# A change to a kernel

A Trainium2 kernel in raw Bass. Each change is traced through the code before it is run; then its result is given, and at the end why.

## The inputs

From the reference program:

~~~python
kernel_name = 'mk_seq_preln_d2_jaxref_r8_ab8d63'
~~~

The reference program's inputs, by name, type and shape:

~~~text
L0_attn_x: float32 [1, 1024, 256]
L0_attn_Wq: float32 [256, 256]
L0_attn_Wk: float32 [256, 256]
L0_attn_Wv: float32 [256, 256]
L0_attn_Wo: float32 [256, 256]
L0_ffn_w_gate_up: float32 [2048, 256]
L0_ffn_w_down: float32 [256, 1024]
L1_attn_wq: float32 [256, 2048]
L1_attn_wk: float32 [256, 512]
L1_attn_wv: float32 [256, 512]
L1_attn_wo: float32 [2048, 256]
L1_ffn_w_fc: float32 [1024, 256]
L1_ffn_w_proj: float32 [256, 1024]
~~~

## The kernel

This version passes the check below. Parts that the changes do not touch are left out, as marked.

~~~python
from contextlib import ExitStack
import concourse.bass as bass
from concourse import mybir
F32 = mybir.dt.float32
F32R = mybir.dt.float32r
F16 = mybir.dt.float16
BF16 = mybir.dt.bfloat16
ALU = mybir.AluOpType
ACT = mybir.ActivationFunctionType
AX = mybir.AxisListType
P = 128
BANK = 512
LN_EPS = 1e-5
BIT_EPS = 1e-6
Q_B = 128.0
MASKED = -1e30
def transformer_program(nc, x_in, wq_a, wk_a, wv_a, wo_a, w_gate_up, w_down,
                        wq_b, wk_b, wv_b, wo_b, w_fc, w_proj, cos_in, sin_in, out):
    T, C = x_in.shape[1], x_in.shape[2]
    NT = T // P
    KC = C // P
    F = w_down.shape[1]
    NF = F // P
    HEAD = 64
    NG = wk_b.shape[1] // HEAD
# ... lines 26 to 33 left out
    identf = sb("identf", 24, [P], F32)
# ... lines 35 to 53 left out
    wgu_nat = sb("wgu_nat", 64, [2 * NF, C], F32)
    wguT_hi = sb("wguT_hi", 80, [KC, 2 * F], F32R)
    wguT_lo = sb("wguT_lo", 96, [KC, 2 * F], F32R)
    wdnT_hi = sb("wdnT_hi", 112, [NF, C], F32R)
    wdnT_lo = sb("wdnT_lo", 120, [NF, C], F32R)
    silu = sb("silu", 128, [2, BANK], F32)
    h32 = sb("h32", 132, [3, BANK], F32)
    hT_hi = sb("hT_hi", 138, [2 * NF, BANK], F32R)
    hT_lo = sb("hT_lo", 170, [2 * NF, BANK], F32R)
    wfc_nat = sb("wfc_nat", 64, [NF, C], F32)
# ... lines 64 to 66 left out
    fcT = sb("fcT", 96.5, [NF, KC, P], F16)
    pjT = sb("pjT", 100.5, [KC, NF, P], F16)
# ... lines 69 to 76 left out
    KQ = 5 * HEAD
# ... lines 78 to 104 left out
    zT_hi = sb("zT_hi", 154, [2, NF, P], F16)
    zT_lo = sb("zT_lo", 158, [2, NF, P], F16)
# ... lines 107 to 129 left out
    with ExitStack() as ctx:
        PS = ctx.enter_context(nc.psum_tensor("PS", [P, 8 * BANK], F32))
        def bank(b, n=1):
            return PS[:, b * BANK:(b + n) * BANK]
# ... lines 134 to 179 left out
        roped_raw, rope_mul, rope_added = sem("roped_raw"), sem("rope_mul"), sem("rope_added")
        qkT_done, qk_hi_done, qk_lo_done = sem("qkT_done"), sem("qk_hi_done"), sem("qk_lo_done")
        scores_done, nmax_done, exp_done = sem("scores_done"), sem("nmax_done"), sem("exp_done")
        p_hi_done, p_lo_done = sem("p_hi_done"), sem("p_lo_done")
        pT_hi_landed = [sem(f"pT_hi_landed{b}") for b in range(3)]
        pT_lo_landed = [sem(f"pT_lo_landed{b}") for b in range(3)]
        pv_done, recip_done, norm_done = sem("pv_done"), sem("recip_done"), sem("norm_done")
        oT_done, oT_hi_done, oT_lo_done = sem("oT_done"), sem("oT_hi_done"), sem("oT_lo_done")
        wo_done = sem("wo_done")
        bit_step = sem("bit_step")
        y_centred, y_done = sem("y_centred"), sem("y_done")
        y_mean_done, gelu_scale_done, z_factor_done = sem("y_mean_done"), sem("gelu_scale_done"), sem("z_factor_done")
        fc_done, gelu_done = sem("fc_done"), sem("gelu_done")
        z_mean_done, z_centred, z_squares_done = sem("z_mean_done"), sem("z_centred"), sem("z_squares_done")
        z_var_done, z_rstd_done, z_done = sem("z_var_done"), sem("z_rstd_done"), sem("z_done")
        zT_done, zT_hi_done, zT_lo_done = sem("zT_done"), sem("zT_hi_done"), sem("zT_lo_done")
        pj_done, result_done = sem("pj_done"), sem("result_done")
        x_dram = x_in.rearrange("a (i p) c -> p (a i) c", p=P)
        out_dram = out.rearrange("a (i p) c -> p (a i) c", p=P)
        def rows(w):
            return w.rearrange("(c p) n -> p c n", p=P)
        STEPS = 8 * NG
        PV_LAG = 3
        def of_step(G):
            g, n = G // 8, G % 8
            if g == NG - 1:
                return g, n, n // 2 % 2, 2 * (n // 4) + n % 2
            return g, n, n // 4, n % 4
# ... lines 208 to 213 stand in the diff
            n = 2 * blocks(G, 0)
            return slice(n, 18) if part else slice(0, n)
        RAMP_JOBS = {0: ("", "v6", "v7"), 1: ("q1t0", "q1t1", "r0"), 2: ("r1", "r2", ""), 3: ("r3", "r4", ""),
                     4: ("kt0", "r5", "r6"), 5: ("", "r7", ""), 6: ("kt1", "q0t0", "q0t1"), 7: ("ot0", "", "ot1")}
        JOBS = {0: ("q1t0", "q1t1", "r0"), 1: ("r1", "r2", "ot2"), 2: ("r3", "r4", ""), 3: ("ot3", "r5", "r6"),
                4: ("kt0", "wo0", "r7"), 5: ("", "wo1", "kt1"), 6: ("q0t0", "wo2", "q0t1"), 7: ("ot0", "wo3", "ot1")}
        LAST_JOBS = {0: ("q1t0", "q1t1", ""), 1: ("", "", "ot2"), 2: ("", "", ""), 3: ("ot3", "wo1", ""),
                     4: ("wo2", "", ""), 5: ("ot0", "wo0", ""), 6: ("wo3", "", ""), 7: ("ot1", "po1", "po2")}
        LAST_WO = (1, 2, 0, 3)
        TAIL_TILES = (2, 3, 4, 5, 0, 1, 6, 7)
        def wo_count(gg, j):
            return 4 * gg + (LAST_WO.index(j) if gg >= NG - 2 else j) + 1
        def owner(G, name):
            g = G // 8
            if name[:2] == "wo" or name in ("ot2", "ot3"):
                return g - 1
            return g if name[:2] in ("ot", "q1", "po") or name[:1] == "v" else g + 1
        def job(G, slot):
            if not 0 <= G < STEPS:
                return ""
            name = (RAMP_JOBS if G < 8 else LAST_JOBS if G >= STEPS - 8 else JOBS)[G % 8][slot]
            return name if name and 0 <= owner(G, name) < NG else ""
        RING = []
        for G in range(STEPS):
            RING += [(G, job(G, 0))] if job(G, 0) else []
            RING += [(G, "pv")] if G >= PV_LAG else []
            RING += [(G, job(G, slot)) for slot in (1, 2) if job(G, slot)]
        RING += [(STEPS, "pv"), (STEPS + 1, "pv"), (STEPS, "ot2"), (STEPS + 2, "pv"), (STEPS + 2, "ot3"),
                 (STEPS + 2, "po0"), (STEPS + 2, "po3")] + [(STEPS + 3, f"pj{t}") for t in range(NT)]
        def side_bank(G, name):
            return 6 + RING.index((G, name)) % 2
# ... lines 245 to 247 left out
        HALVES = [slice(0, BANK), slice(BANK, 2 * BANK)]
# ... lines 249 to 268 left out
        def _(sp):
# ... lines 270 to 273 left out
            for j in range(2):
                sp.dma_start(wgu_nat[:, NF * j:NF * (j + 1), :],
                             rows(w_gate_up)[:, NF * j:NF * (j + 1), :]).then_inc(wgu_landed[j], 16)
# ... lines 277 to 290 left out
            sp.wait_ge(gate_up_done, 2 * NF)
            sp.dma_start(fcT[:].rearrange("p b q n -> p (b q) n"), tern[:, 0, :], transpose=True)\
              .then_inc(ternT_landed, 16)
            sp.dma_start(pjT[:].rearrange("p c i n -> p (c i) n"), tern[:, 1, :], transpose=True)\
# ... lines 295 to 304 left out
            for G in range(STEPS):
# ... lines 306 to 315 left out
        def _(pool):
            nc.gpsimd.memset(identf[:], 0.0).then_inc(const_step, 1)
            nc.gpsimd.memset(scratch[:], 0.0).then_inc(const_step, 1)
            pool.wait_ge(const_step, 2)
            nc.gpsimd.affine_select(out=identf[:], in_=identf[:], compare_op=ALU.not_equal, fill=1.0, base=0,
# ... lines 321 to 335 left out
            nc.gpsimd.tensor_copy(picked[:], identf[:])
# ... lines 337 to 346 left out
            def h_low(n):
                pool.wait_ge(h_hi_done, n + 1)
                nc.gpsimd.tensor_tensor(hT_lo[:, n, :], h32[:, n % 3, :], hT_hi[:, n, :].bitcast(F32),
                                        ALU.subtract).then_inc(h_lo_done, 1)
            for n in range(2 * NF):
# ... lines 352 to 354 left out
            def split_wkq_low(g):
                pool.wait_ge(wkq_hi_done, g + 1)
                nc.gpsimd.tensor_tensor(wkq_lo[:], wkq_nat[:], wkq_hi[:].bitcast(F32),
                                        ALU.subtract).then_inc(wkq_split, 1)
            def split_wo_low(g):
                pool.wait_ge(wo_hi_done, g + 1)
                k = g // (NG - 1)
                nc.gpsimd.tensor_tensor(wo_lo[k][:], wo_nat[k][:], wo_hi[k][:].bitcast(F32),
                                        ALU.subtract).then_inc(wo_split, 1)
# ... lines 364 to 373 left out
            def p_low(G, part):
                sl = part_cols(G, part)
                cols = slice(sl.start * P, sl.stop * P)
# ... lines 377 to 379 left out
                nc.gpsimd.tensor_tensor(p16_lo[G % 2][:, cols], probs[G % 2][:, cols], p16_hi[G % 2][:, cols],
                                        ALU.subtract).then_inc(p_lo_done, 1)
            pool.wait_ge(gate_up_done, 2 * NF)
# ... lines 383 to 389 left out
            for G in range(STEPS):
# ... lines 391 to 409 left out
            def y_centre(t):
                pool.wait_ge(moments_done, 3 * NT + t + 1)
                nc.gpsimd.tensor_scalar(y[:, t, :], x[:, TAIL_TILES[t], :], mean_of(3, t), None,
                                        ALU.subtract).then_inc(y_centred, 1)
            def z_mean(t):
                pool.wait_ge(gelu_done, t + 1)
                nc.gpsimd.tensor_scalar(bit[:, 9, t:t + 1], bit[:, 8, t:t + 1], -1.0 / F, None,
                                        ALU.mult).then_inc(z_mean_done, 1)
# ... lines 418 to 445 left out
        def _(act):
            def x_high(st, hf, c, b):
                act.wait_ge(xT_done, 4 * st + 2 * hf + c + 1)
                dst = (yT_hi if st == 3 else xnT_hi)[:, c, hf * BANK:(hf + 1) * BANK]
                nc.scalar.copy(dst, bank(b)).then_inc(xT_hi_done, 1)
            def w_high(k):
# ... lines 452 to 454 left out
                nc.scalar.copy(dst, src).then_inc(wT_hi_done, 1)
            act.wait_ge(chain_pe, 1)
            nc.scalar.copy(gram[:, 0, :], bank(0)[:, 0:C]).then_inc(chain_act, 1)
# ... lines 458 to 460 left out
            nc.scalar.copy(gram_wk[:, 0, :], bank(2)[:, 0:C]).then_inc(chain_act, 1)
            act.wait_ge(wvT_done, 1)
            nc.scalar.copy(wvT_a[:], bank(6).rearrange("p (c n) -> p c n", c=KC)).then_inc(wvT_kept, 1)
# ... lines 464 to 473 left out
            nc.scalar.copy(attn_wo[:, 0, :], bank(2)[:, 0:C]).then_inc(chain_act, 1)
# ... lines 475 to 477 left out
            nc.scalar.copy(mix_hi[:], two_chunks(0)).then_inc(chain_act, 1)
# ... lines 479 to 483 left out
            for n in range(2 * NF):
# ... lines 485 to 501 left out
                if n == 9:
                    act.wait_ge(wv_landed, 16)
                    nc.scalar.copy(wv_hi[:], wv_nat[:]).then_inc(wv_hi_done, 1)
                if n == 10:
                    act.wait_ge(csT_done, 1)
                    nc.scalar.copy(cs[:].rearrange("p t n -> p (t n)"), bank(6, 2)).then_inc(cs_kept, 1)
# ... lines 508 to 521 left out
            def split_wkq_high(g):
# ... lines 523 to 525 left out
                nc.scalar.copy(wkq_hi[:], wkq_nat[:]).then_inc(wkq_hi_done, 1)
            def split_wo_high(g):
                if g == NG - 1:
                    act.wait_ge(wo_last_landed, 16)
                    act.wait_ge(roped_raw, NT * NG)
                    nc.scalar.copy(wo_hi[1][:], wo_nat[1][:]).then_inc(wo_hi_done, 1)
# ... lines 532 to 535 left out
                nc.scalar.copy(wo_hi[0][:], wo_nat[0][:]).then_inc(wo_hi_done, 1)
# ... lines 537 to 541 left out
            def qk_high(which, par, half, b, index):
                act.wait_ge(qkT_done, index + 1)
                if which == "k":
                    nc.scalar.copy(k_hi[par][:, HALVES[half]], bank(b)).then_inc(qk_hi_done, 1)
                else:
                    nc.scalar.mul(q_hi[par][:, HALVES[half]], bank(b), Q_SCALE).then_inc(qk_hi_done, 1)
            def oT_high(gg, m, b):
                act.wait_ge(oT_done, 4 * gg + m + 1)
                nc.scalar.copy(o_cols(oT_hi, gg, m), bank(b).rearrange("p (a n) -> p a n", a=2)).then_inc(oT_hi_done, 1)
            def side(G, slot):
                name = job(G, slot)
                if name[:2] in ("q1", "q0"):
                    qk_high("q", int(name[1]), int(name[-1]), side_bank(G, name), qk_index(G, name))
                elif name[:2] == "kt":
                    qk_high("k", owner(G, name) % 2, int(name[-1]), side_bank(G, name), qk_index(G, name))
                elif name[:2] == "ot":
                    oT_high(owner(G, name), int(name[-1]), side_bank(G, name))
                elif name[:1] == "v":
                    v_high(int(name[-1]))
# ... lines 561 to 570 left out
            def p_high(G, part):
                sl = part_cols(G, part)
                cols = slice(sl.start * P, sl.stop * P)
# ... lines 574 to 576 left out
                nc.scalar.copy(p16_hi[G % 2][:, cols], probs[G % 2][:, cols]).then_inc(p_hi_done, 1)
# ... lines 578 to 595 left out
            for G in range(STEPS):
                g, n, p, r = of_step(G)
                side(G, 0)
                if G:
                    p_high(G - 1, 1)
                exp_unit(G, 0)
                exp_unit(G, 1)
                side(G, 1)
                exp_unit(G, 2)
                exp_unit(G, 3)
                side(G, 2)
                p_high(G, 0)
                if n == 5 and g + 2 < NG:
                    split_wkq_high(g + 2)
                if n == 0 and g + 2 < NG:
                    load_wkq(g + 2)
                if n == (0 if g == NG - 1 else 4):
                    load_wo(g)
                if n == (1 if g == NG - 1 else 2) and g:
                    split_wo_high(g - 1)
                if n == 3 and g == NG - 1:
                    split_wo_high(g)
            p_high(STEPS - 1, 1)
            act.wait_ge(moments_done, 3 * NT + 4)
            nc.scalar.activation(y_nmean, moments[:, 3, 0:8:2], ACT.Identity, scale=-1.0).then_inc(y_mean_done, 1)
            act.wait_ge(y_mean_done, 1)
            for t in range(4):
                nc.scalar.activation(y[:, t, :], x[:, TAIL_TILES[t], :], ACT.Identity,
                                     bias=y_nmean[:, t:t + 1]).then_inc(y_centred, 1)
# ... lines 625 to 631 stand in the diff
                if t >= 2:
                    act.wait_ge(z_squares_done, t - 1)
                nc.scalar.activation(gelu[:, t % 2, :], bank(2 * (t % 2), 2), ACT.Gelu, scale=bit[:, 3, t:t + 1],
                                     accum_out=bit[:, 8, t:t + 1]).then_inc(gelu_done, 1)
            def centre(t):
                act.wait_ge(z_mean_done, t + 1)
                if t >= 2:
                    act.wait_ge(zT_done, t - 1)
                nc.scalar.activation(z[:, t % 2, :], gelu[:, t % 2, :], ACT.Identity,
                                     bias=bit[:, 9, t:t + 1]).then_inc(z_centred, 1)
            def squares(t):
                if t:
                    act.wait_ge(z_squares_done, t)
                nc.scalar.activation(square[:], gelu[:, t % 2, :], ACT.Square, bias=bit[:, 9, t:t + 1],
                                     accum_out=bit[:, 10, t:t + 1]).then_inc(z_squares_done, 1)
            for c in range(KC):
                x_high(3, 0, c, 4 + c)
            oT_high(NG - 1, 2, side_bank(STEPS, "ot2"))
            gelu_of(0)
            centre(0)
            oT_high(NG - 1, 3, side_bank(STEPS + 2, "ot3"))
            squares(0)
            gelu_of(1)
            centre(1)
            squares(1)
            z_high(0)
            gelu_of(2)
            centre(2)
            gelu_of(3)
# ... lines 661 to 674 stand in the diff
                nc.vector.bn_stats(stats[:, 6 * i:6 * i + 6], x[:, i, :]).then_inc(stats_done, 1)
                dve.wait_ge(stats_done, st * NT + i + 1)
                nc.vector.bn_aggr(moments[:, st, 2 * i:2 * i + 2], stats[:, 6 * i:6 * i + 6]).then_inc(moments_done, 1)
            def normalise(st, i):
                dve.wait_ge(rstd_done, 4 * st + i // 2 + 1 if st < 2 else NT + i + 1)
                nc.vector.tensor_scalar(xn[:, i, :], x[:, i, :], mean_of(st, i), moments[:, st, 2 * i + 1:2 * i + 2],
                                        ALU.subtract, ALU.mult).then_inc(xn_done, 1)
            def x_low(st, hf, c, b):
                dve.wait_ge(xT_hi_done, 4 * st + 2 * hf + c + 1)
                sl = slice(hf * BANK, (hf + 1) * BANK)
                nc.vector.tensor_tensor(xnT_lo[:, c, sl], bank(b), xnT_hi[:, c, sl].bitcast(F32),
                                        ALU.subtract).then_inc(xT_lo_done, 1)
            for i in range(NT):
                if i % 2 == 0:
                    dve.wait_ge(x_landed[i // 2], 16)
                tile_moments(0, i)
                if i % 2 and i > 1:
                    normalise(0, i - 3)
                    normalise(0, i - 2)
            normalise(0, NT - 2)
            normalise(0, NT - 1)
            def w_low(k):
                dve.wait_ge(wT_hi_done, k + 1)
                if k < 8:
                    sl = slice((k // 2) * BANK, (k // 2 + 1) * BANK)
                    nc.vector.tensor_tensor(wguT_lo[:, k % 2, sl], bank(4 + k % 4), wguT_hi[:, k % 2, sl].bitcast(F32),
                                            ALU.subtract).then_inc(wT_lo_done, 1)
                else:
                    sl = slice(2 * (k - 8), 2 * (k - 7))
                    nc.vector.tensor_tensor(wdnT_lo[:, sl, :], bank(4 + k % 4).rearrange("p (i n) -> p i n", i=2),
                                            wdnT_hi[:, sl, :].bitcast(F32), ALU.subtract).then_inc(wT_lo_done, 1)
# ... lines 706 to 731 left out
            nc.vector.tensor_tensor(mix_lo[:], two_chunks(0), mix_hi[:].bitcast(F32),
                                    ALU.subtract).then_inc(chain_dve, 1)
# ... lines 734 to 772 left out
            def ternary(m):
# ... lines 774 to 778 left out
                nc.vector.scalar_tensor_tensor(out=tern[:, m, :], in0=nat, scalar=nthr[:, m:m + 1], in1=above[:],
                                               op0=ALU.is_lt, op1=ALU.subtract).then_inc(tern_done, 1)
            for n in range(2 * NF):
# ... lines 782 to 787 left out
                if n == 3:
# ... lines 789 to 792 left out
                    nc.vector.tensor_scalar(wv_diag[:], identf[:], wv_max, None, ALU.mult).then_inc(wv_diag_done, 1)
# ... lines 794 to 812 left out
                if n == 10:
                    dve.wait_ge(wv_hi_done, 1)
                    nc.vector.tensor_tensor(wv_lo[:], wv_nat[:], wv_hi[:].bitcast(F32),
                                            ALU.subtract).then_inc(wv_lo_done, 1)
# ... lines 817 to 830 left out
            def v_low(t):
                dve.wait_ge(v_hi_done, t + 1)
                nc.vector.scalar_tensor_tensor(out=v_lo[:, t, :].rearrange("p (g d) -> p g d", g=NG),
                                               in0=bank(V_BANK[t]).rearrange("p (g d) -> p g d", g=NG),
                                               scalar=v_scale, in1=v_hi[:, t, :, 0:HEAD], op0=ALU.mult,
                                               op1=ALU.subtract).then_inc(v_lo_done, 1)
            def rope_products(r, b):
# ... lines 838 to 845 left out
                turned = bank(b)[:, 0:KQ].rearrange("p (h two d) -> p h two d", h=5, two=2)[:, :, ::-1, :]
                sines = cs[:, t, HEAD:P].rearrange("p (two d) -> p two d", two=2).unsqueeze(1).broadcast_to(halves)
                nc.vector.tensor_tensor(t_sin[d][:].rearrange("p h (two d) -> p h two d", two=2), turned, sines,
                                        ALU.mult).then_inc(rope_mul, 1)
            def qk_low(which, par, half, b, index):
                dve.wait_ge(qk_hi_done, index + 1)
                if which == "k":
                    nc.vector.tensor_tensor(k_lo[par][:, HALVES[half]], bank(b), k_hi[par][:, HALVES[half]].bitcast(F32),
                                            ALU.subtract).then_inc(qk_lo_done, 1)
                else:
                    nc.vector.scalar_tensor_tensor(out=q_lo[par][:, HALVES[half]], in0=bank(b), scalar=Q_SCALE,
                                                   in1=q_hi[par][:, HALVES[half]].bitcast(F32), op0=ALU.mult,
                                                   op1=ALU.subtract).then_inc(qk_lo_done, 1)
# ... lines 859 to 904 left out
            def oT_low(gg, m, b):
                dve.wait_ge(oT_hi_done, 4 * gg + m + 1)
                nc.vector.tensor_tensor(o_cols(oT_lo, gg, m), bank(b).rearrange("p (a n) -> p a n", a=2),
                                        o_cols(oT_hi, gg, m).bitcast(F32), ALU.subtract).then_inc(oT_lo_done, 1)
# ... lines 909 to 914 left out
            def side(G, slot):
                name = job(G, slot)
                if name[:2] in ("q1", "q0"):
                    qk_low("q", int(name[1]), int(name[-1]), side_bank(G, name), qk_index(G, name))
                elif name[:2] == "kt":
                    qk_low("k", owner(G, name) % 2, int(name[-1]), side_bank(G, name), qk_index(G, name))
                elif name[:2] == "ot":
                    oT_low(owner(G, name), int(name[-1]), side_bank(G, name))
                elif name[:2] in ("wo", "po"):
                    j = int(name[-1])
                    add_out(wo_count(owner(G, name), j), j, side_bank(G, name))
                elif name[:1] == "r":
                    rope_products(NT * owner(G, name) + int(name[-1]), side_bank(G, name))
                elif name[:1] == "v":
                    v_low(int(name[-1]))
            for G in range(STEPS):
                side(G - 1, 2)
                row_max(G, 0)
                side(G, 0)
                if G >= PV_LAG:
                    normalise_o(G - PV_LAG, side_bank(G, "pv"))
                row_max(G, 1)
                side(G, 1)
            side(STEPS - 1, 2)
# ... lines 939 to 945 left out
            def add_last(j):
                add_out(wo_count(NG - 1, j), j, side_bank(STEPS + 2, f"po{j}"))
# ... lines 948 to 952 left out
                nc.vector.bn_aggr(moments[:, 3, 2 * t:2 * t + 2], stats[:, 6 * t:6 * t + 6]).then_inc(moments_done, 1)
            def y_centre(t):
                dve.wait_ge(moments_done, 3 * NT + t + 1)
                nc.vector.tensor_scalar(y[:, t, :], x[:, TAIL_TILES[t], :], mean_of(3, t), None,
                                        ALU.subtract).then_inc(y_centred, 1)
            def quantise(hf):
                tiles = slice(4 * hf, 4 * hf + 4)
                dve.wait_ge(y_centred, 4 * hf + 4)
                step(nc.vector.tensor_reduce(bit[:, 0, tiles], y[:, tiles, :], AX.X, ALU.max,
                                             apply_absolute_value=True))
                step(nc.vector.tensor_scalar(bit[:, 1, tiles], bit[:, 0, tiles], 1.0 / Q_B, None, ALU.mult))
                step(nc.vector.reciprocal(bit[:, 2, tiles], bit[:, 1, tiles]))
                for t in range(4 * hf, 4 * hf + 4):
                    nc.vector.tensor_scalar(y[:, t, :], y[:, t, :], bit[:, 2, t:t + 1], Q_B, ALU.mult,
                                            ALU.min).then_inc(y_done, 1)
            def gelu_scale(hf):
                tiles = slice(4 * hf, 4 * hf + 4)
                dve.wait_ge(rstd_done, 2 * NT + hf + 1)
                nc.vector.scalar_tensor_tensor(out=bit[:, 3, tiles], in0=bit[:, 1, tiles], scalar=ngam[:, 0:1],
                                               in1=rstds[:, tiles, 1], op0=ALU.mult,
                                               op1=ALU.mult).then_inc(gelu_scale_done, 1)
            def y_low(hf, b):
                for c in range(KC):
                    dve.wait_ge(xT_hi_done, 12 + 2 * hf + c + 1)
                    sl = slice(hf * BANK, (hf + 1) * BANK)
                    nc.vector.scalar_tensor_tensor(out=yT_lo[:, c, sl], in0=bank(b + c), scalar=-Q_B,
                                                   in1=yT_hi[:, c, sl], op0=ALU.max,
# ... lines 980 to 987 stand in the diff
                dve.wait_ge(pj_done, t + 1)
                i = TAIL_TILES[t]
                nc.vector.scalar_tensor_tensor(out=x[:, i, :], in0=bank(side_bank(STEPS + 3, f"pj{t}"))[:, 0:C],
                                               scalar=bit[:, 7, t:t + 1], in1=x[:, i, :], op0=ALU.mult,
                                               op1=ALU.add).then_inc(result_done, 1)
            def quantise_z(t):
                dve.wait_ge(z_centred, t + 1)
                step(nc.vector.tensor_reduce(bit[:, 4, t:t + 1], z[:, t % 2, :], AX.X, ALU.max,
                                             apply_absolute_value=True))
                step(nc.vector.tensor_scalar(bit[:, 5, t:t + 1], bit[:, 4, t:t + 1], 1.0 / Q_B, None, ALU.mult))
                step(nc.vector.reciprocal(bit[:, 6, t:t + 1], bit[:, 5, t:t + 1]))
                nc.vector.tensor_scalar(z[:, t % 2, :], z[:, t % 2, :], bit[:, 6, t:t + 1], Q_B, ALU.mult,
                                        ALU.min).then_inc(z_done, 1)
            for t in range(4):
                tail_moments(t)
            normalise_o(STEPS - 3, side_bank(STEPS, "pv"))
            quantise(0)
            normalise_o(STEPS - 2, side_bank(STEPS + 1, "pv"))
            y_low(0, 4)
            gelu_scale(0)
            oT_low(NG - 1, 2, side_bank(STEPS, "ot2"))
            normalise_o(STEPS - 1, side_bank(STEPS + 2, "pv"))
            oT_low(NG - 1, 3, side_bank(STEPS + 2, "ot3"))
            quantise_z(0)
            add_last(0)
            tail_moments(4)
            tail_moments(5)
            add_last(3)
            tail_moments(6)
# ... lines 1017 to 1032 stand in the diff
        def _(pe):
            def product(dst, pairs):
                for n, (lhsT, rhs) in enumerate(pairs):
                    last = nc.tensor.matmul(dst, lhsT, rhs, start=n == 0, stop=n == len(pairs) - 1)
                return last
            def three(lhs, rhs):
                return [(lhs[0], rhs[0]), (lhs[1], rhs[0]), (lhs[0], rhs[1])]
            def x_transposes(st, hf, first_bank):
                src = y if st == 3 else xn
                for c in range(KC):
                    for q in range(4):
                        i = 4 * hf + q
                        if c == 0 and st == 1:
                            pe.wait_ge(xn_done, NT + i + 1)
                        elif c == 0 and st > 1:
                            pe.wait_ge(y_done if st == 3 else xn_done, (0 if st == 3 else st * NT) + i + 1)
                        last = nc.tensor.transpose(bank(first_bank + 2 * hf + c)[:, q * P:(q + 1) * P],
                                                   src[:, i, c * P:(c + 1) * P], identf[:])
                    last.then_inc(xT_done, 1)
            for i in range(NT):
                pe.wait_ge(xn_done, i + 1)
                for m in range(KC):
                    last = nc.tensor.matmul(bank(m)[:, 0:C], xn[:, i, m * P:(m + 1) * P], xn[:, i, :], start=i == 0,
                                            stop=i == NT - 1)
                    if i == NT - 1:
                        last.then_inc(chain_pe, 1)
            pe.wait_ge(const_ready, 1)
            x_transposes(0, 0, 4)
            def w_transposes(k):
# ... lines 1062 to 1069 left out
                elif k < 8:
# ... lines 1071 to 1073 left out
                for q in range(4):
                    src = wgu_nat[:, 4 * (k // 2) + q, (k % 2) * P:(k % 2 + 1) * P] if k < 8 else \
                        wdn_nat[:, q % 2, (2 * (k - 8) + q // 2) * P:(2 * (k - 8) + q // 2 + 1) * P]
                    last = nc.tensor.transpose(bank(4 + k % 4)[:, q * P:(q + 1) * P], src, identf[:])
                last.then_inc(wT_done, 1)
# ... lines 1079 to 1087 left out
            for f in range(KC):
                for c in range(KC):
                    last = nc.tensor.transpose(bank(6)[:, f * C + c * P:f * C + (c + 1) * P],
                                               wv_a_sb[:, c, f * P:(f + 1) * P], identf[:])
            last.then_inc(wvT_done, 1)
# ... lines 1093 to 1112 left out
            for j in range(4):
                for t in (2 * j, 2 * j + 1):
                    tok = slice(t * P, (t + 1) * P)
                    last = product(bank(j)[:, (t % 2) * C:(t % 2 + 1) * C],
                                   [pr for c in range(KC) for pr in
                                    three((xnT_hi[:, c, tok], xnT_lo[:, c, tok]), (mix_hi[:, c, :], mix_lo[:, c, :]))])
                last.then_inc(mixed_done, 1)
            pe.wait_ge(wT_lo_done, 8)
            x_transposes(1, 0, 4)
            def gate_up(n):
                hf, ft = n // NF, n % NF
# ... lines 1124 to 1127 left out
                tok = slice(hf * BANK, (hf + 1) * BANK)
                for half in range(2):
                    ft_s = slice(half * F + ft * P, half * F + (ft + 1) * P)
                    dst = bank(2 * (n % 2) + half)
                    for c in range(KC):
                        if ft == 0 and half == 0:
# ... lines 1134 to 1136 left out
                    for c in range(KC):
                        if ft == 0 and half == 0:
                            pe.wait_ge(xT_lo_done, 4 + 2 * hf + c + 1)
                        last = nc.tensor.matmul(dst, wguT_hi[:, c, ft_s], xnT_lo[:, c, tok], start=False,
                                                stop=c == KC - 1)
                last.then_inc(gate_up_done, 1)
            def down(j):
# ... lines 1144 to 1148 left out
                for t in (2 * j, 2 * j + 1):
                    tok = slice((t % 4) * P, (t % 4 + 1) * P)
                    dst = bank(4 + j)[:, (t % 2) * C:(t % 2 + 1) * C]
                    for i in range(NF):
                        if t % 4 == 0:
                            pe.wait_ge(h_lo_done, hf * NF + i + 1)
                        for k, (h, w) in enumerate(three((hT_hi[:, hf * NF + i, tok], hT_lo[:, hf * NF + i, tok]),
                                                         (wdnT_hi[:, i, :], wdnT_lo[:, i, :]))):
                            last = nc.tensor.matmul(dst, h, w, start=i == 0 and k == 0, stop=i == NF - 1 and k == 2)
                last.then_inc(down_done, 1)
            for n in range(2 * NF):
# ... lines 1160 to 1172 left out
                if n == 9:
                    pe.wait_ge(rope_landed, 32)
                    for t in range(NT):
                        last = nc.tensor.transpose(bank(6, 2)[:, t * P:(t + 1) * P], rope_nat[:, t * P:(t + 1) * P],
                                                   identf[:])
                    last.then_inc(csT_done, 1)
# ... lines 1179 to 1186 left out
            def rope_project(r, b):
                if r % NT == 0:
                    pe.wait_ge(wkq_split, r // NT + 1)
                tok = slice((r % NT) * P, (r % NT + 1) * P)
# ... lines 1191 to 1193 left out
            def values(t):
                tok = slice(t * P, (t + 1) * P)
# ... lines 1196 to 1198 left out
            def qk_transposes(which, gg, half, b):
                first = {"k": 0, "q0": P, "q1": 2 * P}[which]
                pe.wait_ge(rope_added, NT * gg + 4 * (half + 1))
                for q in range(4):
                    last = nc.tensor.transpose(bank(b)[:, q * P:(q + 1) * P], roped[:, 4 * half + q, first:first + P],
                                               identf[:])
                last.then_inc(qkT_done, 1)
# ... lines 1206 to 1239 left out
            def scores(G, part):
# ... lines 1241 to 1248 left out
                rows_of = (slice(0, HEAD), slice(HEAD, P))
                q_cols = slice(i * P, (i + 1) * P)
# ... lines 1251 to 1260 left out
                for c0, w in pieces:
                    ends = c0 + w == width
                    at = offset + c0
                    cols = slice(c0, c0 + max(w, 256))
                    dst = [bank(SCORE_BANK[part][a] + at // BANK)[:, at % BANK:at % BANK + max(w, 256)] for a in range(2)]
                    pairs = ((q_hi[p], k_hi[g % 2]), (q_lo[p], k_hi[g % 2]), (q_hi[p], k_lo[g % 2]))
                    for m, (q, k) in enumerate(pairs):
                        for a in range(2):
                            last = nc.tensor.matmul(dst[a], q[rows_of[a], q_cols], k[rows_of[a], cols],
                                                    start=m == 0 and not (part == 0 and ends),
                                                    stop=m == 2 and not (part == 1 and ends), skip_group_check=True)
                if part == 1:
                    last = mask(False, True)
                last.then_inc(scores_done, 1)
            def pv(G, b):
# ... lines 1276 to 1278 left out
                for pT, landed in ((pT_hi, pT_hi_landed), (pT_lo, pT_lo_landed)):
                    pe.wait_ge(landed[buf], 16 * turn)
                    for part in range(2):
                        n, c = blocks(G, part), part_cols(G, part).start
                        for a in range(2):
                            u = (2 * part + a) * (HEAD + 1)
                            for j in range(n):
                                p_block = pT[buf][:, c + a * n + j, :]
                                last = nc.tensor.matmul(o[:, u:u + HEAD + 1], p_block, v_hi[:, j, g, :], start=first,
# ... lines 1288 to 1292 left out
                last.then_inc(pv_done, 1)
            def o_transposes(gg, m, b):
# ... lines 1295 to 1297 left out
                for at, (i, G, part) in enumerate(tiles):
                    o = o32[G % 4][:, 2 * part:2 * part + 2, :].rearrange("p u d -> p (u d)")
                    last = nc.tensor.transpose(bank(b)[:, at * P:(at + 1) * P], o, identf[:])
                last.then_inc(oT_done, 1)
            def out_project(gg, j, b):
# ... lines 1303 to 1305 left out
                for t in (2 * j, 2 * j + 1):
                    tok = slice(t * P, (t + 1) * P)
                    last = product(bank(b)[:, (t % 2) * C:(t % 2 + 1) * C],
                                   [pr for p in range(2) for pr in
                                    three((oT_hi[:, p, tok], oT_lo[:, p, tok]), (hi[:, p, :], lo[:, p, :]))])
                last.then_inc(wo_done, 1)
            def emptied(G, name):
                if name[:1] == "v":
                    pe.wait_ge(v_lo_done, int(name[-1]) + 1)
                elif name == "pv":
                    pe.wait_ge(norm_done, G - PV_LAG + 1)
                elif name[:2] in ("wo", "po"):
                    pe.wait_ge(x_added, 8 + wo_count(owner(G, name) if G < STEPS else NG - 1, int(name[-1])))
                elif name[:2] == "pj":
                    pe.wait_ge(result_done, int(name[-1]) + 1)
                elif name[:2] == "ot":
                    pe.wait_ge(oT_lo_done, 4 * (owner(G, name) if G < STEPS else NG - 1) + int(name[-1]) + 1)
                elif name[:1] == "r":
                    pe.wait_ge(rope_mul, NT * owner(G, name) + int(name[-1]) + 1)
                else:
                    pe.wait_ge(qk_lo_done, qk_index(G, name) + 1)
            def side(G, name):
                if not name:
                    return
                index = RING.index((G, name))
                if index >= 2:
                    emptied(*RING[index - 2])
                elif name == "v7":
                    pe.wait_ge(v_lo_done, 6)
                b = side_bank(G, name)
                if name[:1] == "v":
                    values(int(name[-1]))
                elif name == "pv":
                    pv(G - PV_LAG, b)
                elif name[:2] in ("wo", "po"):
                    out_project(owner(G, name) if G < STEPS else NG - 1, int(name[-1]), b)
                elif name[:2] == "pj":
                    pj(int(name[-1]), b)
                elif name[:2] == "ot":
                    o_transposes(owner(G, name) if G < STEPS else NG - 1, int(name[-1]), b)
                elif name[:1] == "r":
                    rope_project(NT * owner(G, name) + int(name[-1]), b)
                else:
                    qk_transposes(name[:-2], owner(G, name), int(name[-1]), b)
            def fc(t):
                if t == 0:
                    pe.wait_ge(ternT_landed, 32)
                if t >= 2:
                    pe.wait_ge(gelu_done, t - 1)
                pe.wait_ge(xT_lo_done, 14 if t < 4 else 16)
                tok = slice(t * P, (t + 1) * P)
                for n in range(2):
                    cols = slice(n * NF // 2, (n + 1) * NF // 2)
                    last = product(bank(2 * (t % 2) + n), [(yT[:, c, tok], fcT[:, cols, c, :])
                                                           for c in range(KC) for yT in (yT_hi, yT_lo)])
# ... lines 1361 to 1376 stand in the diff
                side(G, job(G, 0))
                if G >= PV_LAG:
                    side(G, "pv")
                side(G, job(G, 1))
                side(G, job(G, 2))
            side(STEPS, "pv")
            pe.wait_ge(exp_done, 4 * STEPS)
            side(STEPS + 1, "pv")
            x_transposes(3, 0, 4)
            side(STEPS, "ot2")
            fc(0)
            side(STEPS + 2, "pv")
            side(STEPS + 2, "ot3")
            fc(1)
            side(STEPS + 2, "po0")
            side(STEPS + 2, "po3")
# ... lines 1393 to 1406 stand in the diff
    import numpy as np
    freqs = (np.float32(10000.0) ** (-np.arange(0, head, 2, dtype=np.float32) / np.float32(head))).astype(np.float32)
    theta = np.outer(freqs, np.arange(tokens, dtype=np.float32)).astype(np.float32)
    cos = np.cos(theta).astype(np.float32)
    sin = np.sin(theta).astype(np.float32)
    return (np.ascontiguousarray(np.concatenate([cos, cos] * heads)),
            np.ascontiguousarray(np.concatenate([-sin, sin] * heads)))
def kernel(**inputs):
    import numpy as np
    import concourse.bacc as bacc
    from concourse import mybir as _mybir
    from concourse.bass_utils import run_bass_kernel_spmd
    nc = bacc.Bacc("TRN2", target_bir_lowering=False, num_devices=1)
    cos, sin = rope_tables(1024, 64, 2)
    arrays = {name: np.ascontiguousarray(inputs[name]) for name in _INS}
    arrays["rope_cos"], arrays["rope_sin"] = cos, sin
    args = [nc.dram_tensor(n, a.shape, _mybir.dt.from_np(a.dtype), kind="ExternalInput").ap() for n, a in arrays.items()]
    out = nc.dram_tensor("out_0", (1, 1024, 256), F32, kind="ExternalOutput").ap()
    transformer_program(nc, *args, out)
    r = run_bass_kernel_spmd(nc, [arrays], core_ids=[0])
    return r.results[0]["out_0"]
~~~

## The check

Each version is built for the chip and then run in the instruction-level simulator with its race detector on. The run must end, and the outputs must be finite and agree with the reference within bounds. A version can fail by a data race, a semaphore race, a deadlock, NaN or inf, wrong values, a read of memory that it has not written, or a refusal by the build. The simulator fills memory that was never written with NaN and refuses most reads of bytes that still belong to an earlier tile.

## Change 1, to the kernel above

~~~diff
--- before.py
+++ after.py
@@ -208,6 +208,8 @@
         def blocks(G, part):
             r = of_step(G)[3]
             return 4 - r if part else 5 + r
+        def z_bank(t):
+            return {NT - 2: 0, NT - 1: 2}.get(t, 4)
         def q_tile(G, part):
             return blocks(G, part) - 1
         def part_cols(G, part):
@@ -625,7 +627,13 @@
             nc.scalar.activation(col(58), s_sum[:, 0:1], ACT.Gelu)
             def z_high(t):
                 act.wait_ge(zT_done, t + 1)
-                nc.scalar.copy(zT_hi[:, t % 2], bank(4, 2).rearrange("p (i n) -> p i n", i=NF)).then_inc(zT_hi_done, 1)
+                nc.scalar.copy(zT_hi[:, t % 2], bank(z_bank(t), 2).rearrange("p (i n) -> p i n", i=NF))\
+                  .then_inc(zT_hi_done, 1)
+            def last_z_high(k):
+                half = slice(k * NF // 2, (k + 1) * NF // 2)
+                act.wait_ge(zT_done, NT + k)
+                nc.scalar.copy(zT_hi[:, (NT - 1) % 2, half], bank(z_bank(NT - 1) + k).rearrange("p (i n) -> p i n", n=P))\
+                  .then_inc(zT_hi_done, 1)
             def gelu_of(t):
                 act.wait_ge(fc_done, t + 1)
                 act.wait_ge(gelu_scale_done, t // 4 + 1)
@@ -661,14 +669,20 @@
             squares(2)
             for c in range(KC):
                 x_high(3, 1, c, 2 + c)
+            squares(3)
             z_high(1)
-            for t in range(3, NT):
+            for t in range(3, NT - 1):
                 centre(t)
-                if t + 1 < NT:
-                    gelu_of(t + 1)
+                gelu_of(t + 1)
                 z_high(t - 1)
-                squares(t)
-            z_high(NT - 1)
+                if 3 < t < NT - 2:
+                    squares(t)
+            centre(NT - 1)
+            z_high(NT - 2)
+            squares(NT - 2)
+            squares(NT - 1)
+            last_z_high(0)
+            last_z_high(1)
         @block.vector
         def _(dve):
             def tile_moments(st, i):
@@ -980,8 +994,16 @@
                                                    op1=ALU.subtract).then_inc(xT_lo_done, 1)
             def z_low(t):
                 dve.wait_ge(zT_hi_done, t + 1)
-                nc.vector.scalar_tensor_tensor(out=zT_lo[:, t % 2], in0=bank(4, 2).rearrange("p (i n) -> p i n", i=NF),
+                nc.vector.scalar_tensor_tensor(out=zT_lo[:, t % 2],
+                                               in0=bank(z_bank(t), 2).rearrange("p (i n) -> p i n", i=NF),
                                                scalar=-Q_B, in1=zT_hi[:, t % 2], op0=ALU.max,
+                                               op1=ALU.subtract).then_inc(zT_lo_done, 1)
+            def last_z_low(k):
+                half = slice(k * NF // 2, (k + 1) * NF // 2)
+                dve.wait_ge(zT_hi_done, NT + k)
+                nc.vector.scalar_tensor_tensor(out=zT_lo[:, (NT - 1) % 2, half],
+                                               in0=bank(z_bank(NT - 1) + k).rearrange("p (i n) -> p i n", n=P),
+                                               scalar=-Q_B, in1=zT_hi[:, (NT - 1) % 2, half], op0=ALU.max,
                                                op1=ALU.subtract).then_inc(zT_lo_done, 1)
             def result(t):
                 dve.wait_ge(z_factor_done, t + 1)
@@ -1017,16 +1039,17 @@
             tail_moments(7)
             y_centre(6)
             y_centre(7)
+            z_low(0)
             quantise(1)
             quantise_z(1)
-            z_low(0)
             y_low(1, 2)
             gelu_scale(1)
             for t in range(2, NT):
                 quantise_z(t)
                 z_low(t - 1)
                 result(t - 2)
-            z_low(NT - 1)
+            last_z_low(0)
+            last_z_low(1)
             result(NT - 2)
             result(NT - 1)
         @block.tensor
@@ -1361,16 +1384,38 @@
                 last.then_inc(fc_done, 1)
             def z_transposes(t):
                 pe.wait_ge(z_done, t + 1)
-                if t >= 1:
+                if z_bank(t) != 4:
+                    pe.wait_ge(gelu_done, t + 1)
+                elif t >= 1:
                     pe.wait_ge(zT_lo_done, t)
                 for i in range(NF):
-                    last = nc.tensor.transpose(bank(4, 2)[:, i * P:(i + 1) * P], z[:, t % 2, i * P:(i + 1) * P],
-                                               identf[:])
-                last.then_inc(zT_done, 1)
+                    turned = nc.tensor.transpose(bank(z_bank(t), 2)[:, i * P:(i + 1) * P], z[:, t % 2, i * P:(i + 1) * P],
+                                                 identf[:])
+                    if i == NF - 1 or t == NT - 1 and i == NF // 2 - 1:
+                        turned.then_inc(zT_done, 1)
             def pj(t, b):
                 pe.wait_ge(zT_lo_done, t + 1)
                 product(bank(b)[:, 0:C], [(zT[:, t % 2, i, :], pjT[:, :, i, :])
                                           for i in range(NF) for zT in (zT_hi, zT_lo)]).then_inc(pj_done, 1)
+            def pj_high(t):
+                b = side_bank(STEPS + 3, f"pj{t}")
+                emptied(STEPS + 3, f"pj{t - 2}")
+                for i in range(NF):
+                    if t < NT - 1:
+                        pe.wait_ge(zT_hi_done, t + 1)
+                    else:
+                        pe.wait_ge(zT_hi_done, NT + 2 * i // NF)
+                    nc.tensor.matmul(bank(b)[:, 0:C], zT_hi[:, t % 2, i, :], pjT[:, :, i, :], start=i == 0, stop=False)
+            def pj_low(t):
+                b = side_bank(STEPS + 3, f"pj{t}")
+                for i in range(NF):
+                    if t < NT - 1:
+                        pe.wait_ge(zT_lo_done, t + 1)
+                    else:
+                        pe.wait_ge(zT_lo_done, NT + 2 * i // NF)
+                    last = nc.tensor.matmul(bank(b)[:, 0:C], zT_lo[:, t % 2, i, :], pjT[:, :, i, :], start=False,
+                                            stop=i == NF - 1)
+                last.then_inc(pj_done, 1)
             for G in range(STEPS):
                 scores(G, 0)
                 scores(G, 1)
@@ -1393,14 +1438,21 @@
             z_transposes(0)
             fc(2)
             fc(3)
+            side(STEPS + 3, "pj0")
             pe.wait_ge(gelu_done, 4)
             x_transposes(3, 1, 0)
-            for t in range(1, NT):
+            z_transposes(1)
+            fc(4)
+            for t in range(2, NT - 1):
                 z_transposes(t)
                 side(STEPS + 3, f"pj{t - 1}")
                 if t + 3 < NT:
                     fc(t + 3)
-            side(STEPS + 3, f"pj{NT - 1}")
+            pj_high(NT - 2)
+            z_transposes(NT - 1)
+            pj_low(NT - 2)
+            pj_high(NT - 1)
+            pj_low(NT - 1)
 _INS = ["L0_attn_x", "L0_attn_Wq", "L0_attn_Wk", "L0_attn_Wv", "L0_attn_Wo", "L0_ffn_w_gate_up", "L0_ffn_w_down",
         "L1_attn_wq", "L1_attn_wk", "L1_attn_wv", "L1_attn_wo", "L1_ffn_w_fc", "L1_ffn_w_proj"]
 def rope_tables(tokens, head, heads):
~~~

### Trace

1. Hunks in order.
 - `z_bank(t)`: banks 0-1 for t=6, 2-3 for t=7, otherwise 4-5.
 - ACT: `z_high` reads `z_bank(t)`; new `last_z_high(k)` copies half of tile 7 on `zT_done` and `zT_hi_done`.
 - ACT tail: `squares(3)` moves ahead of `z_high(1)` and `centre(3)`; `squares(6)` moves behind `centre(7)` and `z_high(6)`; tile 7 is copied in halves.
 - DVE: `z_low` uses `z_bank`; new `last_z_low(k)`.
 - DVE tail: `z_low(0)` moves ahead of `quantise(1)`; tile 7 is finished in halves.
 - PE: `z_transposes` gets a new bank, a `gelu_done` wait and two increments for tile 7; `pj_high` and `pj_low` are new.
 - PE tail: pj0 comes ahead of `x_transposes(3, 1, 0)`; tiles 6 and 7 are interleaved.

2. Sizes. `x` has NT=8 tiles (1024 tokens) and KC=2. `bank(2 * (t % 2), 2)` holds one F-wide fc output, and `bank(4, 2).rearrange(..., i=NF)` matches zT's P-wide blocks, so NF=8. For `last_z_high(k)`, `half` is 0:4 or 4:8, and `bank(2 + k)` with n=128 gives i=4. Source and destination are both [128, 4, 128]. The DVE operation has one PSUM input and one SBUF input, and its fp16 output goes to SBUF. These operands are legal.

3. Do the counts for tile 7 agree? Tiles 0..6 raise `zT_done` to 7. Tile 7 raises it at i=3 to 8 and at i=7 to 9. `last_z_high(k)` waits for `NT + k`, which is 8 and 9. `zT_hi_done` reaches 7, 8, 9, and `last_z_low` waits for 8 and 9. `zT_lo_done` does the same. In `pj_high(7)`, `NT + 2 * i // NF` is 8 for i=0..3 and 9 for i=4..7. These counts agree.

4. Are banks 0-3 free for tiles 6 and 7? fc(6) writes banks 0-1 and gelu(6) reads them; `pe.wait_ge(gelu_done, t + 1)` waits for 7. fc(7) writes banks 2-3, and the wait is for 8. No fc follows fc(7), which is issued in the t=4 trip. When ACT reads bank 2, the four transposes into it are complete at `zT_done` 8, and PE is then in bank 3. DVE reads bank 2 after `zT_hi_done` 8, while ACT is in bank 3. No bank is shared at one time.

5. Is the pj6 group broken by the transposes inside it? Its side bank is 6 or 7, and the transposes go to 2-3. The Trainium skill's PSUM page says that clearing written bits reaches only the bank written, so pj6's bits stay. pj7 uses the other side bank, since consecutive RING entries alternate. `emptied(STEPS + 3, f"pj{t - 2}")` protects each bank: pj6 waits for `result_done` 5 and pj7 for 6. DVE issues result(4) in trip 6 and result(5) in trip 7, and neither needs pj6.

6. Is a zT slot reused early? `z_high(t)` overwrites slot t%2 once used by pj(t-2). PE issues pj(t-2) before `z_transposes(t)`: pj0 before tile 2, pj4 before tile 6, pj5 before tile 7. The TensorE page states that matmuls complete in program order, so `zT_done` covers those reads.

7. Can the moved pj0 and `z_low(0)` block? `z_low(0)` needs `z_high(0)`, which needs `z_transposes(0)`, which needs `quantise_z(0)`; that is earlier on DVE. pj0 needs `z_low(0)` and the x add of po0, made by `add_last(0)`, also earlier. PE then needs `gelu_done` 4 and `y_done` 8. gelu(3) needs fc(3), issued before pj0; `quantise(1)` follows `z_low(0)`. `z_transposes(1)` needs `quantise_z(1)`, and fc(4) needs `y_low(1, 2)`, which follows `x_high(3, 1, ...)`. No cycle appears in the printed lines.

8. The new ACT order is `centre(2)`, `gelu_of(3)`, `squares(2)`, `x_high(3,1,0)`, `x_high(3,1,1)`, `squares(3)`, `z_high(1)`, `centre(3)`. `squares(3)` reads `gelu[:, 1, :]` with `bias=bit[:, 9, t:t + 1]`, here `bit[:, 9, 3]`. Who writes that column? GpSimd's `z_mean(3)`: `nc.gpsimd.tensor_scalar(bit[:, 9, t:t + 1], bit[:, 8, t:t + 1], -1.0 / F, ...)`, started by `gelu_done` 4 and announced by `z_mean_done` 4.

9. What makes ACT wait for `z_mean_done` 4 before `squares(3)`? The function `squares` holds only `act.wait_ge(z_squares_done, t)`, here 3, which is ACT's own `squares(2)`. Until now the wait came from `centre(t)`, `act.wait_ge(z_mean_done, t + 1)`, issued before `squares(t)`. Ahead of `squares(3)` the last one is `centre(2)`, which waits for 3. `centre(3)`, which waits for 4, now comes after it.

10. Could an indirect chain close this? The `x_high(3,1,c)` calls wait for `xT_done` 15 and 16. PE gives those after `gelu_done` 4 and `y_done` 8. `gelu_done` 4 only permits `z_mean(3)` to start. `y_done` 8 comes from `quantise(1)`, behind `y_centred` 8, whose members include GpSimd's own y_centre calls. Those need only the moments of tiles 4 and 5, taken soon after `quantise_z(0)`. The GpSimd order is in left-out lines, but no printed wait carries `z_mean(3)` into `y_centred`, `y_done` or `xT_done`. `z_low(0)` and `quantise_z(0)` concern tile 0. No printed chain orders the pair, so ACT can read the bias while GpSimd writes it, or before.

11. The other moved squares: `squares(6)` and `squares(7)` follow `centre(7)`, which waits for `z_mean_done` 8. `squares(4)` and `squares(5)` follow their own centres in the loop (`3 < t < NT - 2`). Every tile is squared once. The reuse of gelu also holds: gelu(7) waits for `z_squares_done` 6, made by `squares(5)` in the trip before. `centre(3)` now reads gelu slot 1 after `squares(3)`; gelu(5) overwrites it later on the same ACT queue, behind `centre(4)`, whose wait for `z_mean_done` 5 needs `gelu_done` 5 from gelu(4), issued after `centre(3)`.

12. One more doubt: `centre(7)` now precedes `squares(6)`. If GpSimd waited for `z_squares_done` 7 before `z_mean(7)`, ACT and GpSimd would block each other. That GpSimd order is left out, so this remains unsettled and would come later in the run than tile 3.

13. Weighing: the half-tile counts, bank moves and split accumulation close. The missing wait before `squares(3)` stands: the read of `bit[:, 9, 3]` is separated from its cross-engine writer by no printed semaphore. The forecast is a data race on that SBUF column, met before the possible trouble at tile 7. A pass would need left-out GpSimd code to place `z_mean(3)` ahead of a y_centre.

Verdict before the run: it fails with a data race (chance of passing: 15 in 100).

### Result

The version failed with a data race.

~~~text
RaceCondition: Single-core race (core 0)
READ(bit_144) without proper synchronization with prior op WRITE(bit_144) which is Pool instruction #347, but this READ is only synchronized with Pool instructions through #344.
Prior Instruction I-1194 :  PL TensorScalarPtr wait:S[gelu_done]>=4 out=[dt.float32@bit_144_set+75:[[88, 128], [1, 1]]] in=[dt.float32@bit_144_set+67:[[88, 128], [1, 1]], -0.0009765625] op0=AluOpType.mult reverse0=False op1=AluOpType.bypass reverse1=False apply_transpose=False is_tensor_scalar_addr=False is_scalar_tensor_tensor=False is_tensor_tensor_scan=False negate_second_output=False  update:S[z_mean_done]++1
Current Instruction I-2574 : ACT Activation wait:S[z_squares_done]>=3 out=[dt.bfloat16@square_143_set:[[1024, 128], [1, 1024]], dt.float32@bit_144_set+83:[[88, 128], [1, 1]]] in=[dt.float32@gelu_139_set+1024:[[2048, 128], [1, 1024]], dt.float32@bit_144_set+75:[[88, 128], [1, 1]], 1, 0] func=ActivationFunctionType.Square  update:S[z_squares_done]++1
  Fil
~~~

## Trying a fix

Step 9 found it. I-2574 is `squares(3)`, waiting only for `z_squares_done` 3; Pool #347, I-1194, writes its bias `bit[:, 9, 3]` and raises `z_mean_done`. A `z_mean_done` wait inside `squares` keeps the early call; the message is cut at "Fil".

~~~diff
--- before.py
+++ after.py
@@ -649,4 +649,5 @@
                                      bias=bit[:, 9, t:t + 1]).then_inc(z_centred, 1)
             def squares(t):
+                act.wait_ge(z_mean_done, t + 1)
                 if t:
                     act.wait_ge(z_squares_done, t)
~~~

For tile 3 the new wait counts 4, so the bias has landed, and through Pool's `gelu_done` 4 so has the gelu slot. Every other call follows a centre with the same wait. The early wait blocks only if left-out Pool code needs `z_high(1)` before `z_mean(3)`, which is unlikely. The larger risk is the one of step 12: `centre(7)` before `squares(6)` deadlocks if Pool takes tile 6's variance before `z_mean(7)`. A pass is still more likely. Chance of passing: 75 in 100.

The patched version passed the check.

The run confirms that the wait removes the race, and that the doubt of step 12 ends in no deadlock; the patched version was not run on a chip. The wait cures the fault and keeps `squares(3)` early, giving up only its start before `z_mean(3)`. The forecast guessed at left-out Pool lines, and its "only" is too narrow: Pool code that needed `squares(3)` first would block too. No other printed squares call lacks the order.

## Why change 1 failed

The deciding rule is in the Trainium skill: engines run in parallel and synchronize only through semaphores. In the passing kernel `centre(t)` was issued before `squares(t)` on the same queue, and its `act.wait_ge(z_mean_done, t + 1)` covered both reads of the bias. On a chip ACT could square with a stale bias and spoil tile 3's variance; whether timing would show it is not run.

The trace in hindsight. The forecast was right. Steps 8 to 10 decided it, and they hold. Step 10 rested on the left-out GpSimd order; the message settles that, since it shows ACT's ordering with Pool stopping short of the write. Step 12 left open whether GpSimd holds back `z_mean(7)` for `squares(6)`; the patched version keeps `centre(7)` before `squares(6)` and passes, so that deadlock does not occur in the simulator. The halved tile 7, the bank moves and the split accumulation of steps 3 to 6 also stand in the patched version.

To carry over. When an instruction is moved ahead of another on the same engine, list the waits it inherited from that neighbour, and check that every access that must follow another engine's write or read is still ordered after it, by a wait of its own, by an earlier wait on the same queue, or by a chain of waits.
